# A change to a kernel

A Trainium2 kernel in raw Bass. Each change is traced through the code before it is run; then its result is given, and at the end why.

## The inputs

From the reference program:

~~~python
kernel_name = 'mk_sandwich_d2_jaxref_r8_e1bb50'
~~~

The reference program's inputs, by name, type and shape:

~~~text
L0_attn_data: float32 [2, 1024, 128]
L0_attn_W_qkv: float32 [128, 3072]
L0_attn_b_qkv: float32 [3072]
L0_attn_W_out: float32 [1024, 128]
L0_attn_b_out: float32 [128]
L0_ffn_enc_W: float32 [128, 256]
L0_ffn_enc_b: float32 [256]
L0_ffn_s2c_W: float32 [256, 64]
L0_ffn_s2c_b: float32 [64]
L0_ffn_rW1: float32 [64, 64]
L0_ffn_rb1: float32 [64]
L0_ffn_rW2: float32 [64, 8]
L0_ffn_rb2: float32 [8]
L0_ffn_We1: float32 [8, 64, 128]
L0_ffn_be1: float32 [8, 128]
L0_ffn_We2: float32 [8, 128, 64]
L0_ffn_be2: float32 [8, 64]
L0_ffn_c2s_W: float32 [64, 256]
L0_ffn_c2s_b: float32 [256]
L0_ffn_dec_W: float32 [256, 128]
L0_ffn_dec_b: float32 [128]
L0_ffn_ln_g: float32 [128]
L0_ffn_ln_b: float32 [128]
L1_attn_w_qkv: float32 [384, 128]
L1_attn_b_qkv: float32 [384]
L1_attn_w_o: float32 [128, 128]
L1_attn_b_o: float32 [128]
L1_ffn_Wr: float32 [128, 8]
L1_ffn_W1: float32 [8, 128, 512]
L1_ffn_b1: float32 [8, 512]
L1_ffn_W2: float32 [8, 512, 128]
L1_ffn_b2: float32 [8, 128]
~~~

## The kernel

This version passes the check below. Parts that the changes do not touch are left out, as marked.

~~~python
from contextlib import ExitStack
import concourse.bass as bass
from concourse import mybir
F32 = mybir.dt.float32
F32R = mybir.dt.float32r
BF16 = mybir.dt.bfloat16
ALU = mybir.AluOpType
ACT = mybir.ActivationFunctionType
X = mybir.AxisListType.X
P = 128
EPS = 1e-5
BANK = 512
TILES = BANK // P
LEAST = -3.0e38
HEADS, HD = 16, 64
PAIRS = HEADS // 2
RING = 4
# ... lines 18 to 24 stand in the diff
    if not (isinstance(value, int) and value <= 0):
        eng.wait_ge(sem, value)
class Chain:
    def __init__(self, eng, sem, before=0):
        self.eng, self.sem, self.before, self.n = eng, sem, before, 0
    def link(self, ins):
        ins.then_inc(self.sem, 1)
        self.n += 1
        self.eng.wait_ge(self.sem, self.before + self.n)
def embed(nc, m, s):
    with ExitStack() as ctx:
# ... lines 36 to 39 left out
        turned = [ctx.enter_context(nc.psum_tensor(f"em_turned{c}", [P, BANK], F32)) for c in range(4)]
        block = ctx.enter_context(nc.Block())
        @block.sync
        def _(sp):
            sp.dma_start(m.b_out[:, :], m.inputs["b_out_row"].unsqueeze(1)).then_inc(s["bias_loaded"], 16)
            for c in range(4):
                n, t0 = c // 2, (c % 2) * TILES
                sp.dma_start(m.x[:, c * TILES:(c + 1) * TILES, :],
# ... lines 48 to 58 left out
        def _(dve):
# ... lines 60 to 62 left out
            for c in range(4):
# ... lines 64 to 71 left out
                ch.link(nc.vector.reciprocal(rstd[:, c, :], rstd[:, c, :]))
# ... lines 73 to 76 left out
            for c in range(4):
                dve.wait_ge(s["em_hi"], c + 1)
                cols = slice(c * BANK, (c + 1) * BANK)
                nc.vector.tensor_tensor(m.xT_lo[:, cols], m.xT[:, cols], m.xT_hi[:, cols].bitcast(F32),
                                        ALU.subtract).then_inc(s["em_lo"], 1)
        @block.scalar
        def _(act):
# ... lines 84 to 88 left out
            for c in range(4):
                act.wait_ge(s["em_turned"], c + 1)
                cols = slice(c * BANK, (c + 1) * BANK)
                nc.scalar.copy(m.xT[:, cols], turned[c][:, :])
                nc.scalar.copy(m.xT_hi[:, cols], turned[c][:, :]).then_inc(s["em_hi"], 1)
# ... lines 94 to 101 left out
def attention(nc, m, s):
    with ExitStack() as ctx:
        def sb(name, shape, dt=F32):
            return ctx.enter_context(nc.sbuf_tensor(name, shape, dt))
        w_raw = sb("w_raw", [P, 2, P])
        w_hi = sb("w_hi", [P, 2, P], F32R)
        w_lo = sb("w_lo", [P, 2, P], F32R)
        w_v = sb("w_v", [P, P])
        w_out = sb("w_out", [P, P])
        b_qk = sb("b_qk", [P, 2])
        b_v = sb("b_v", [P, P])
        q_both = [[sb(f"q_both{b}{h}", [P, 1024], F32R) for h in range(2)] for b in range(2)]
        q_shift = [[sb(f"q_shift{b}{h}", [P, 1024], F32R) for h in range(2)] for b in range(2)]
        k_hi = [[sb(f"k_hi{b}{h}", [P, 1024], F32R) for h in range(2)] for b in range(2)]
        k_lo = [[sb(f"k_lo{b}{h}", [P, 1024], F32R) for h in range(2)] for b in range(2)]
        v = [sb(f"v{b}", [P, 8, P]) for b in range(2)]
        probs = [sb(f"probs{h}", [P, RING, 1024]) for h in range(2)]
        key_sum = [[sb(f"key_sum{b}{h}", [P, 1024]) for h in range(2)] for b in range(2)]
# ... lines 120 to 126 stand in the diff
        shared = [ctx.enter_context(nc.psum_tensor(f"shared{b}", [P, BANK], F32)) for b in range(2)]
        HALF = [slice(0, HD), slice(HD, P)]
        OTHER = [HALF[1], HALF[0]]
        SHIFT_ROW = [HD, 0]
        C = [slice(0, BANK), slice(BANK, 2 * BANK)]
        def order_of_uses(prev, nxt):
# ... lines 133 to 148 stand in the diff
                self.before, self.at = before, order_of_uses(prev, nxt)
            def bank(self, *name):
                return self.at[name] % 2
            def earlier(self, *name):
                return self.before + self.at[name] // 2
        PREP, POST = PREP_USES // 2, POST_USES // 2
        prologue = Uses(0, prev=False)
        def uses_in(p, n, first=False, last=False):
            if first:
                return Uses(PREP, prev=False)
            return Uses(2 * PREP + (p * 2 + n - 1) * (PREP + POST), nxt=not last)
        epilogue = Uses(2 * PREP + (2 * PAIRS - 2) * (PREP + POST) + POST, nxt=False)
        W = m.inputs["W_qkv"].rearrange("d (c n) -> d c n", c=3)
        B = m.inputs["b_qkv"].rearrange("(c n) -> n c", c=3)
        block = ctx.enter_context(nc.Block())
        @block.sync
        def _(sp):
            def load_pair(p):
                cols = bass.ts(p, P)
                sp.dma_start(w_raw[:, :, :], W[:, 0:2, cols]).then_inc(s["pair_loaded"], 16)
                sp.dma_start(w_v[:, :], W[:, 2, cols]).then_inc(s["pair_loaded"], 16)
# ... lines 170 to 188 stand in the diff
                wait(pe, s["shared_free"][u.bank(*name)], u.earlier(*name))
# ... lines 190 to 222 stand in the diff
                for c in range(2):
                    out = take(u, f"row{h}", c)
                    for t in range(TILES):
                        j = c * TILES + t
# ... lines 227 to 244 stand in the diff
                    wait(pe, s["raw_out_ready"], p * 2 + n)
                for c in range(2):
# ... lines 247 to 253 stand in the diff
                for c in range(2):
                    out = take(u, "sum", c)
                    for h in range(2):
                        last = nc.tensor.matmul(out[HALF[h], :], m.ones[:, HALF[h]], key_sum[n][h][:, C[c]],
                                                start=True, stop=True)
                    last.then_inc(s["shared_full"][u.bank("sum", c)], 1)
            def project_out(u, p, n):
                pe.wait_ge(s["w_out_loaded"], p * 16 + 16)
                pe.wait_ge(s["normalised"], p * 2 + n + 1)
                for c in range(2):
                    out = take(u, "proj", c)
                    nc.tensor.matmul(out[:, :], w_out[:, :], heads_out[:, C[c]], start=True, stop=True
                                     ).then_inc(s["shared_full"][u.bank("proj", c)], 1)
            def step(p, n, prepared, first=False, last=False):
# ... lines 268 to 304 stand in the diff
            with pe.Fori(1, PAIRS - 1) as p:
                u = step(p, 0, uses_in(p - 1, 1))
# ... lines 307 to 313 stand in the diff
        def _(act):
            def got(u, *name):
                act.wait_ge(s["shared_full"][u.bank(*name)], u.earlier(*name) + 1)
                return shared[u.bank(*name)]
            def leading(u, what, n):
                j = "qk".index(what)
                if what == "q":
                    places = [(q_both[n][0], 0, 0), (q_shift[n][0], 0, 0), (q_both[n][1], 1, 1), (q_shift[n][1], 1, 1)]
                else:
                    places = [(k_hi[n][0], 0, 0), (k_hi[n][0], 1, 0), (k_hi[n][1], 0, 1), (k_hi[n][1], 1, 1)]
                for c in range(2):
                    ps = got(u, what, c)
                    for to, half, h in places:
                        last = nc.scalar.activation(to[HALF[half], C[c]], ps[HALF[h], :], ACT.Identity,
                                                    bias=b_qk[HALF[h], j:j + 1])
                    last.then_inc(s["leading_ready"], 1)
            def shift_rows(u, h, n):
                r = SHIFT_ROW[h]
                for c in range(2):
# ... lines 333 to 338 stand in the diff
                    act.wait_ge(s["scores_ready"][h], st * 8 + kt + 1)
                    if kt >= RING or not first:
                        act.wait_ge(s["weighed"], st * 8 + kt - RING + 1)
                        act.wait_ge(s["keys_added"][h], st * 7 + (max(kt - RING, 1) if kt >= RING else kt + RING - 7))
                    nc.scalar.activation(probs[h][:, kt % RING, :], scores[h][:, :], ACT.Exp,
                                         scale=HD ** -0.5).then_inc(s["exp_done"][h], 1)
            def fetch_out(p, n):
                st = p * 2 + n
                act.wait_ge(s["weighed"], st * 8 + 8)
                wait(act, s["normalised"], st)
                nc.scalar.copy(raw_out[:, :], pv[:, :]).then_inc(s["raw_out_ready"], 1)
# ... lines 350 to 366 stand in the diff
            leading(prologue, "q", 0)
            leading(prologue, "k", 0)
            shift_rows(prologue, 0, 0)
            shift_rows(prologue, 1, 0)
            step(0, 0, first=True)
            step(0, 1)
            with act.Fori(1, PAIRS - 1) as p:
                step(p, 0)
                step(p, 1)
# ... lines 376 to 381 stand in the diff
                dve.wait_ge(s["shared_full"][u.bank(*name)], u.earlier(*name) + 1)
                return shared[u.bank(*name)]
            def done(u, *name):
                dve.wait_ge(s["shared_free"][u.bank(*name)], u.earlier(*name) + 1)
            def remainders(u, what, p, n):
                j = "qk".index(what)
                for c in range(2):
                    ps = got(u, what, c)
                    dve.wait_ge(s["leading_ready"], (p * 2 + n) * 4 + 2 * j + c + 1)
                    for h in range(2):
                        lead = (q_both if what == "q" else k_hi)[n][h][HALF[h], C[c]]
                        to = q_both[n][h][OTHER[h], C[c]] if what == "q" else k_lo[n][h][HALF[h], C[c]]
                        last = nc.vector.scalar_tensor_tensor(out=to, in0=ps[HALF[h], :], scalar=b_qk[HALF[h], j:j + 1],
                                                              in1=lead.bitcast(F32), op0=ALU.add, op1=ALU.subtract)
                    last.then_inc(s["shared_free"][u.bank(what, c)], 1)
            def values(u, n):
                bias = b_v[:, :].unsqueeze(1).broadcast_to([P, TILES, P])
                for j in range(2):
                    ps = got(u, "v", j)
                    nc.vector.tensor_tensor(v[n][:, j * TILES:(j + 1) * TILES, :],
                                            ps[:, :].rearrange("p (t d) -> p t d", t=TILES), bias, ALU.add
                                            ).then_inc(s["shared_free"][u.bank("v", j)], 1)
            def find_maxima(u, slot):
                for i in MAXIMA[slot]:
                    h, qt, kc = i // 16, i % 16 // 2, i % 2
                    ps = got(u, "max", i)
                    nc.vector.tensor_reduce(maxima[:, h, qt, kc:kc + 1], ps[:, :], X, ALU.max
                                            ).then_inc(s["shared_free"][u.bank("max", i)], 1)
                    if i % 16 == 15:
                        done(u, "max", i - 1)
# ... lines 412 to 424 stand in the diff
                for c in range(2):
                    ps = got(u, "proj", c)
                    y = m.yT[:, n * 1024 + c * BANK:n * 1024 + (c + 1) * BANK]
                    nc.vector.tensor_tensor(y, ps[:, :], y, ALU.add).then_inc(s["shared_free"][u.bank("proj", c)], 1)
            def split_weights(p):
                dve.wait_ge(s["pair_loaded"], p * 64 + 64)
                nc.vector.tensor_copy(w_hi[:, :, :], w_raw[:, :, :]).then_inc(s["w_hi_ready"], 1)
                dve.wait_ge(s["w_hi_ready"], p + 1)
                nc.vector.tensor_tensor(w_lo[:, :, :], w_raw[:, :, :], w_hi[:, :, :].bitcast(F32), ALU.subtract
                                        ).then_inc(s["w_split"], 1)
            def step(p, n, first=False, last=False):
# ... lines 436 to 444 stand in the diff
                    if kt == 0:
# ... lines 446 to 455 stand in the diff
            nc.vector.memset(m.yT[:, :], 0.0).then_inc(s["yT_clear"], 1)
            dve.wait_ge(s["yT_clear"], 1)
            nc.vector.tensor_scalar(m.yT[:, :], m.yT[:, :], m.b_out[:, 0:1], None, ALU.add)
            remainders(prologue, "q", 0, 0)
            remainders(prologue, "k", 0, 0)
            values(prologue, 0)
            for slot in MAXIMA:
                find_maxima(prologue, slot)
            step(0, 0, first=True)
            step(0, 1)
            with dve.Fori(1, PAIRS - 1) as p:
                step(p, 0)
# ... lines 468 to 474 stand in the diff
            for b in range(2):
                nc.gpsimd.memset(q_shift[b][0][OTHER[0], :].bitcast(F32), 0.0)
                nc.gpsimd.memset(q_shift[b][1][OTHER[1], :].bitcast(F32), 0.0)
                nc.gpsimd.memset(k_lo[b][0][OTHER[0], :].bitcast(F32), 0.0)
                last = nc.gpsimd.memset(k_lo[b][1][OTHER[1], :].bitcast(F32), 0.0)
            last.then_inc(s["cleared"], 1)
            pool.wait_ge(s["cleared"], 1)
            for b in range(2):
                for h in range(2):
                    r = SHIFT_ROW[h]
                    last = nc.gpsimd.memset(k_lo[b][h][r:r + 1, :].bitcast(F32), 1.0)
            last.then_inc(s["filled"], 1)
            def step(p, n, first=False):
                st = p * 2 + n
                for kt in range(1, 8):
                    for h in range(2):
                        pool.wait_ge(s["exp_done"][h], st * 8 + kt + 1)
                        if kt == 1:
                            if not (first or (isinstance(p, int) and p == 0)):
                                pool.wait_ge(s["normalised"], st - 1)
                            a = probs[h][:, 0, :]
                        else:
                            pool.wait_ge(s["keys_added"][h], st * 7 + kt - 1)
# ... lines 498 to 500 left out
            step(0, 0, first=True)
            step(0, 1)
            with pool.Fori(1, PAIRS) as p:
                step(p, 0)
                step(p, 1)
class Norms:
    def __init__(self, nc, chain, carrier, var_ready, root_ready, eps, stats, mv, rstd, i, each):
        self.nc, self.chain, self.var_ready, self.root_ready, self.eps = nc, chain, var_ready, root_ready, eps
        self.carrier = carrier
        self.stats, self.mv, self.rstd, self.done = stats, mv, rstd, i * each
    def norm(self, src, out):
# ... lines 512 to 520 left out
        self.done = self.done + 1
        dve.wait_ge(self.root_ready, self.done)
        self.chain.link(nc.vector.reciprocal(self.rstd[:, :], self.rstd[:, :]))
# ... lines 524 to 527 left out
    def root(self, act):
        self.done = self.done + 1
        act.wait_ge(self.var_ready, self.done)
# ... lines 531 to 534 left out
def pick_two(nc, ch, t, logits, bias, rank, weights_wanted, weights_ready, value):
# ... lines 536 to 544 left out
    def choose(values, best, chosen):
        ch.link(nc.vector.tensor_reduce(best[:, :], values, X, ALU.max))
        ch.link(nc.vector.tensor_tensor(t.score[:, :, :], values, wide(best), ALU.is_equal))
        ch.link(nc.vector.tensor_tensor(t.score[:, :, :], t.score[:, :, :], ranks, ALU.mult))
        ch.link(nc.vector.tensor_reduce(t.first[:, :], t.score[:, :, :], X, ALU.max))
        ch.link(nc.vector.tensor_tensor(chosen[:, :, :], t.score[:, :, :], wide(t.first), ALU.is_equal))
# ... lines 551 to 563 left out
def gating_buffers(sb, name):
    g = Buffers()
    g.logit, g.score, g.rest, g.chosen1, g.chosen2, g.gates = (
        sb(f"{name}_{what}", [P, TILES, EXPERTS]) for what in ("logit", "score", "rest", "chosen1", "chosen2", "gates"))
    g.best1, g.best2, g.first, g.gap, g.weight1, g.weight2 = (
        sb(f"{name}_{what}", [P, TILES]) for what in ("best1", "best2", "first", "gap", "weight1", "weight2"))
# ... lines 570 to 573 left out
def ffn0(nc, m, s):
    with ExitStack() as ctx:
        def sb(name, shape, dt=F32):
            return ctx.enter_context(nc.sbuf_tensor(name, shape, dt))
# ... lines 578 to 594 left out
        yT = sb("yT_chunk", [P, BANK])
        post = sb("post", [P, TILES, P])
        xn = sb("xn", [P, TILES, P])
        xT_hi, xT_lo = sb("xT_hi_chunk", [P, BANK], F32R), sb("xT_lo_chunk", [P, BANK], F32R)
        spikes = sb("spikes", [P, 2, BANK])
        cont = sb("cont", [P, BANK], F32R)
        router = sb("router", [M0, BANK])
        hidden = [sb(f"hidden{b}", [P, BANK]) for b in range(2)]
        part = sb("part", [P, TILES, M0])
        mixed = sb("mixed", [P, TILES, M0])
        gates_T = sb("gates_T", [EXPERTS, BANK])
        moe = sb("moe", [M0, BANK])
        decoded = sb("decoded", [P, TILES, P])
        xT2 = sb("xT2", [P, BANK])
        stats, mv, rstd = sb("stats0", [P, TILES, 6]), sb("mv0", [P, TILES, 2]), sb("rstd0", [P, TILES])
        g = gating_buffers(sb, "g0")
        def pb(name, shape):
            return ctx.enter_context(nc.psum_tensor(name, shape, F32))
        turned = pb("turned", [P, BANK])
        wide = pb("wide", [P, 2, BANK])
        narrow = pb("narrow", [P, BANK])
        small = pb("small", [P, BANK])
        hid = [pb(f"hid{b}", [P, BANK]) for b in range(2)]
        eout = pb("eout", [P, BANK])
# ... lines 619 to 624 left out
        def _(sp):
            def load(dst, src):
                sp.dma_start(dst, src).then_inc(s["f0_loaded"], 16)
# ... lines 628 to 656 left out
        def _(pe):
# ... lines 658 to 660 left out
            last.then_inc(s["qkv_turned"], 1)
            pe.wait_ge(s["f0_zeros"], 1)
            pe.wait_ge(s["f0_split"], 1)
            pe.wait_ge(s["qkv_T_ready"], 1)
            with pe.Fori(0, CHUNKS) as i:
# ... lines 666 to 691 left out
                for c in range(2):
                    cols = slice(c * P, (c + 1) * P)
# ... lines 694 to 751 left out
        def _(act):
            act.wait_ge(s["qkv_turned"], 1)
            nc.scalar.copy(qkv_T[:, :, :], turned[:, 0:3 * P].rearrange("p (c d) -> p c d", c=3)
                           ).then_inc(s["qkv_T_ready"], 1)
            with act.Fori(0, CHUNKS) as i:
                now = i + 1
                norms = Norms(nc, None, m.carrier, s["f0_var"], s["f0_root"], m.eps, stats, mv, rstd, i, NORMS0)
                nc.scalar.copy(yT[:, :], m.yT[:, bass.ts(i, BANK)]).then_inc(s["f0_yT"], 1)
# ... lines 760 to 762 left out
                nc.scalar.copy(xT_hi[:, :], turned[:, :]).then_inc(s["f0_xT_hi"], 1)
# ... lines 764 to 784 left out
                nc.scalar.copy(gates_T[:, :], small[0:EXPERTS, :]).then_inc(s["f0_gates_T"], 1)
                act.wait_ge(s["f0_moe_sum"], now)
                nc.scalar.copy(moe[:, :], narrow[0:M0, :]).then_inc(s["f0_moe"], 1)
# ... lines 788 to 797 left out
                nc.scalar.copy(xT2[:, :], turned[:, :]).then_inc(s["f0_xT2"], 1)
# ... lines 799 to 870 left out
def linear_attention(nc, m, s):
    with ExitStack() as ctx:
        w_raw = ctx.enter_context(nc.sbuf_tensor("wo_raw", [P, P], F32))
        w_ordered = ctx.enter_context(nc.sbuf_tensor("wo_ordered", [P, P], F32))
        w_T = ctx.enter_context(nc.sbuf_tensor("wo_T", [P, P], F32))
        same_head = ctx.enter_context(nc.sbuf_tensor("same_head", [P, HEADS1], F32))
        vk = ctx.enter_context(nc.sbuf_tensor("vk", [P, 2, P], F32))
        turned = ctx.enter_context(nc.psum_tensor("wo_turned", [P, P], F32))
# ... lines 879 to 882 left out
        def _(sp):
            sp.dma_start(w_raw[:, :], m.inputs["w_o1"]).then_inc(s["wo_loaded"], 16)
        @block.tensor
        def _(pe):
            for b in range(2):
# ... lines 888 to 890 left out
                last.then_inc(s["vk_summed"], 1)
            pe.wait_ge(s["wo_ordered"], 1)
            nc.tensor.transpose(turned[:, :], w_ordered[:, :], m.ident[:, :]).then_inc(s["wo_turned"], 1)
            pe.wait_ge(s["wo_ready"], 1)
            for b in range(2):
                pe.wait_ge(s["vk_masked"], b + 1)
                nc.tensor.matmul(mix[b][:, :], vk[:, b, :], w_T[:, :], start=True, stop=True).then_inc(s["mixed1"], 1)
        @block.scalar
        def _(act):
            act.wait_ge(s["wo_turned"], 1)
            nc.scalar.copy(w_T[:, :], turned[:, :]).then_inc(s["wo_ready"], 1)
        @block.vector
        def _(dve):
            dve.wait_ge(s["wo_loaded"], 16)
            nc.vector.tensor_copy(w_ordered[:, :].rearrange("p (d h) -> p d h", h=HEADS1),
                                  w_raw[:, :].rearrange("p (h d) -> p d h", h=HEADS1)).then_inc(s["wo_ordered"], 1)
            nc.vector.tensor_reduce(same_head[:, :], m.ident[:, :].rearrange("p (d h) -> p h d", h=HEADS1), X, ALU.add
                                    ).then_inc(s["same_head"], 1)
            dve.wait_ge(s["same_head"], 1)
            for b in range(2):
                dve.wait_ge(s["vk_summed"], b + 1)
                nc.vector.tensor_tensor(vk[:, b, :].rearrange("p (d h) -> p d h", h=HEADS1),
                                        vk_sum[b][:, :].rearrange("p (d h) -> p d h", h=HEADS1),
                                        same_head[:, :].unsqueeze(1).broadcast_to([P, DH1, HEADS1]), ALU.mult
                                        ).then_inc(s["vk_masked"], 1)
            for b in range(2):
                dve.wait_ge(s["mixed1"], b + 1)
                for c in range(2):
                    last = nc.vector.tensor_copy(m.mix[:, b * 2 + c, :], mix[b][:, :])
            last.then_inc(s["mix_ready"], 1)
# ... lines 921 to 924 left out
def ffn1(nc, m, s):
    with ExitStack() as ctx:
        def sb(name, shape, dt=F32):
            return ctx.enter_context(nc.sbuf_tensor(name, shape, dt))
# ... lines 929 to 938 left out
        xT = sb("xT1", [P, BANK])
        xT_hi, xT_lo = sb("xT_hi1", [P, BANK], F32R), sb("xT_lo1", [P, BANK], F32R)
        hidden = [sb(f"hidden1_{b}", [P, BANK]) for b in range(HC)]
        part = sb("part1", [P, TILES, P])
        mixed = sb("mixed1", [P, TILES, P])
# ... lines 944 to 946 left out
        def pb(name, shape):
            return ctx.enter_context(nc.psum_tensor(name, shape, F32))
# ... lines 949 to 951 left out
        eout = [pb(f"eout1_{b}", [P, BANK]) for b in range(2)]
# ... lines 953 to 958 left out
        def _(sp):
            for e in range(EXPERTS):
                sp.dma_start(w1_raw[:, e, :], m.inputs["W1"][e]).then_inc(s["w1_loaded"][e], 16)
                sp.dma_start(w2[:, e, :, :], m.inputs["W2"][e].rearrange("(c p) d -> p c d", p=P)).then_inc(s["w1_loaded"][e], 16)
            sp.dma_start(b1[:, :, :], m.inputs["b1"].rearrange("e (c p) -> p e c", p=P)).then_inc(s["f1_loaded"], 16)
            with sp.Fori(0, CHUNKS) as i:
                sp.wait_ge(s["f1_x_out"], i + 1)
                sp.dma_start(m.out_tiles[:, bass.ts(i, TILES), :], m.x[:, bass.ts(i, TILES), :]).then_inc(s["stored"], 16)
            sp.wait_ge(s["stored"], 16 * CHUNKS)
        @block.gpsimd
        def _(pool):
            for dst, src in ((bo[:, :], m.inputs["b_o1"].partition_broadcast(P)), (wr[:, :], m.inputs["Wr"]), (b2[:, :], m.inputs["b2"])):
# ... lines 971 to 973 left out
        def _(pe):
            pe.wait_ge(s["f1_small_loaded"], 48)
            pe.wait_ge(s["f1_loaded"], 16)
            with pe.Fori(0, CHUNKS) as i:
# ... lines 978 to 989 left out
                for t in range(TILES):
                    last = nc.tensor.matmul(logits[:, t, :], xT[:, t * P:(t + 1) * P], wr[:, :], start=True, stop=True)
                last.then_inc(s["f1_logits"], 1)
                def expert_hidden(e, c):
# ... lines 994 to 996 left out
                    cols = slice(c * P, (c + 1) * P)
                    nc.tensor.matmul(hid[c][:, :], w1_hi[:, e, cols], xT_hi[:, :], start=True, stop=False)
                    nc.tensor.matmul(hid[c][:, :], w1_hi[:, e, cols], xT_lo[:, :], start=False, stop=False)
                    nc.tensor.matmul(hid[c][:, :], w1_lo[:, e, cols], xT_hi[:, :], start=False, stop=True
# ... lines 1001 to 1009 left out
                for e in range(EXPERTS):
                    pe.wait_ge(s["w1_split"], e + 1)
# ... lines 1012 to 1028 left out
        def _(act):
            with act.Fori(0, CHUNKS) as i:
                now = i + 1
                norms = Norms(nc, None, m.carrier, s["f1_var"], s["f1_root"], m.eps, stats, mv, rstd, i, NORMS1)
                nc.scalar.copy(qT[:, :], m.qT[:, bass.ts(i, BANK)]).then_inc(s["f1_qT"], 1)
# ... lines 1034 to 1036 left out
                nc.scalar.copy(xT[:, :], turned[:, :])
                nc.scalar.copy(xT_hi[:, :], turned[:, :]).then_inc(s["f1_xT_hi"], 1)
# ... lines 1039 to 1048 left out
                nc.scalar.copy(gates_T[:, :], small[0:EXPERTS, :]).then_inc(s["f1_gates_T"], 1)
                norms.root(act)
        @block.vector
        def _(dve):
            for e in range(EXPERTS):
                dve.wait_ge(s["w1_loaded"][e], 32)
                nc.vector.tensor_copy(w1_hi[:, e, :], w1_raw[:, e, :]).then_inc(s["w1_hi_ready"], 1)
                dve.wait_ge(s["w1_hi_ready"], e + 1)
                nc.vector.tensor_tensor(w1_lo[:, e, :], w1_raw[:, e, :], w1_hi[:, e, :].bitcast(F32), ALU.subtract
                                        ).then_inc(s["w1_split"], 1)
            with dve.Fori(0, CHUNKS) as i:
# ... lines 1060 to 1071 left out
                nc.vector.tensor_tensor(xT_lo[:, :], turned[:, :], xT_hi[:, :].bitcast(F32), ALU.subtract
# ... lines 1073 to 1076 left out
                for e in range(EXPERTS):
                    gate = g.gates[:, :, e:e + 1].broadcast_to([P, TILES, P])
                    dve.wait_ge(s["f1_eout"], i * (EXPERTS * HC) + (e + 1) * HC)
                    to = part if e else mixed
                    nc.vector.tensor_tensor(to[:, :, :], eout_t[e % 2], gate, ALU.mult).then_inc(s["f1_part"], 1)
                    if e:
                        dve.wait_ge(s["f1_part"], i * EXPERTS + (e + 1))
                        ch.link(nc.vector.tensor_tensor(mixed[:, :, :], mixed[:, :, :], part[:, :, :], ALU.add))
# ... lines 1085 to 1094 left out
          "L1_attn_w_qkv", "L1_attn_b_qkv", "L1_attn_w_o", "L1_attn_b_o",
          "L1_ffn_Wr", "L1_ffn_W1", "L1_ffn_b1", "L1_ffn_W2", "L1_ffn_b2"]
SHORT = ["data", "W_qkv", "b_qkv", "W_out", "b_out_row", "enc_W", "enc_b", "s2c_W", "s2c_b", "rW1", "rb1", "rW2", "rb2",
         "We1", "be1", "We2", "be2", "c2s_W", "c2s_b", "dec_W", "dec_b", "ln_g", "ln_b",
         "w_qkv1", "b_qkv1", "w_o1", "b_o1", "Wr", "W1", "b1", "W2", "b2"]
SEMAPHORES = """
bias_loaded cleared em_dve em_hi em_lo em_sqrt em_turned em_var em_xn eps_ready f0_cont f0_cont_hi f0_cont_lo
f0_dec f0_dec_sum f0_decoded f0_dve f0_enc f0_enc2 f0_eout f0_gap f0_gates f0_gates_T f0_gates_turned
f0_hidden f0_hidden_sum f0_kv f0_kv_read f0_loaded f0_logits f0_mixed f0_moe f0_moe_sum f0_part f0_q f0_qT
f0_root f0_router f0_spikes f0_spikes2 f0_split f0_tanh f0_var f0_w_hi f0_weights f0_x2_turned f0_xT2 f0_xT_hi
# ... lines 1105 to 1113 stand in the diff
    m = Buffers()
    m.inputs = inputs
    m.out_tiles = out.rearrange("n (t p) d -> p (n t) d", p=P)
    with ExitStack() as ctx:
        def sb(name, shape, dt=F32):
            return ctx.enter_context(nc.sbuf_tensor(name, shape, dt))
        ctx.enter_context(nc.allow_non_contiguous_dma(reason="biases as columns"))
        s = {name: ctx.enter_context(nc.semaphore(name)) for name in SEMAPHORES}
        for name, count in SEMAPHORE_LISTS.items():
            s[name] = [ctx.enter_context(nc.semaphore(f"{name}{i}")) for i in range(count)]
        m.x = sb("x", [P, 16, P])
        m.xT = sb("xT", [P, 2048])
        m.xT_hi = sb("xT_hi", [P, 2048], F32R)
        m.xT_lo = sb("xT_lo", [P, 2048], F32R)
# ... lines 1128 to 1130 left out
        m.qT = m.xT
# ... lines 1132 to 1139 left out
def kernel(**inputs):
# ... lines 1141 to 1145 left out
    for name, short in zip(INPUTS, SHORT):
        a = _np.ascontiguousarray(inputs[name])
        arrays[f"in_{name}_dram"] = a
        args[short] = nc.dram_tensor(f"in_{name}_dram", a.shape, mybir.dt.from_np(a.dtype), kind="ExternalInput").ap()
    out = nc.dram_tensor("out_dram", (2, 1024, P), F32, kind="ExternalOutput").ap()
# ... lines 1151 to 1153 left out
~~~

## The check

Each version is built for the chip and then run in the instruction-level simulator with its race detector on. The run must end, and the outputs must be finite and agree with the reference within bounds. A version can fail by a data race, a semaphore race, a deadlock, NaN or inf, wrong values, a read of memory that it has not written, or a refusal by the build. The simulator fills memory that was never written with NaN and refuses most reads of bytes that still belong to an earlier tile.

## Change 1, to the kernel above

~~~diff
--- before.py
+++ after.py
@@ -18,7 +18,8 @@
 PREP_USES = 42
 POST_USES = 4
 STEP_USES = PREP_USES + POST_USES
-MAXIMA = {2: range(0, 4), 3: range(4, 11), 4: range(11, 18), 5: range(18, 25), 6: range(25, 32)}
+PIECES = 8
+MAXIMA = {3: range(0, 8), 4: range(8, 16), 5: range(16, 24), 6: range(24, 32)}
 class Buffers:
     pass
 def wait(eng, sem, value):
@@ -120,7 +121,11 @@
         maxima = sb("maxima", [P, 2, 8, 2])
         neg_max = sb("neg_max", [P, 2, 8], BF16)
         raw_out = sb("raw_out", [P, 1024])
+        row_sum = sb("row_sum", [P, 1024])
+        sum_cols = sb("sum_cols", [P, 2, 8])
+        inv_cols = sb("inv_cols", [P, 2, 8])
         inv_sum = sb("inv_sum", [P, 1024])
+        inv_dram = nc.dram_tensor("inv_sums", [2, 2, 1024], F32, kind="Internal").ap()
         heads_out = sb("heads_out", [P, 1024])
         scores = [ctx.enter_context(nc.psum_tensor(f"scores{h}", [P, 1024], F32)) for h in range(2)]
         pv = ctx.enter_context(nc.psum_tensor("pv", [P, 1024], F32))
@@ -133,16 +138,15 @@
             order = []
             if nxt:
                 order += [("q", 0), ("q", 1), ("k", 0), ("k", 1), ("v", 0), ("v", 1)]
-                order += [("max", i) for i in MAXIMA[2]]
             if prev:
                 order += [("sum", 0), ("sum", 1)]
             if nxt:
-                order += [("max", i) for i in MAXIMA[3]]
+                order += [("max", i) for slot in (3, 4, 5) for i in MAXIMA[slot]] + [("row0", 0), ("row0", 1)]
+                order += [("max", i) for i in MAXIMA[6]]
             if prev:
                 order += [("proj", 0), ("proj", 1)]
             if nxt:
-                order += [("max", i) for slot in (4, 5) for i in MAXIMA[slot]] + [("row0", 0), ("row0", 1)]
-                order += [("max", i) for i in MAXIMA[6]] + [("row1", 0), ("row1", 1)]
+                order += [("row1", 0), ("row1", 1)]
             return {name: k for k, name in enumerate(order)}
         class Uses:
             def __init__(self, before, prev=True, nxt=True):
@@ -170,19 +174,43 @@
                 sp.dma_start(b_qk[:, :], B[cols, 0:2]).then_inc(s["pair_loaded"], 16)
                 sp.dma_start(b_v[:, :], m.inputs["b_qkv"][bass.ds(p * P + 2 * HEADS * HD, P)].partition_broadcast(P)
                              ).then_inc(s["pair_loaded"], 16)
-            def pair(p, first=False, last=False):
+            def next_pair(p, first=False):
                 u = uses_in(p, 0, first=first)
-                if not last:
-                    sp.wait_ge(s["shared_free"][u.bank("v", 1)], u.earlier("v", 1) + 1)
-                    load_pair(p + 1)
+                sp.wait_ge(s["shared_free"][u.bank("v", 1)], u.earlier("v", 1) + 1)
+                load_pair(p + 1)
+            def out_weights(p, first=False):
                 if not first:
+                    u = uses_in(p, 0)
                     sp.wait_ge(s["shared_free"][u.bank("proj", 1)], u.earlier("proj", 1) + 1)
                 sp.dma_start(w_out[:, :], m.inputs["W_out"][bass.ts(p, P), :]).then_inc(s["w_out_loaded"], 16)
+            def invert(p, n, u):
+                st = p * 2 + n
+                for c in range(2):
+                    sp.wait_ge(s["shared_free"][u.bank("sum", c)], u.earlier("sum", c) + 1)
+                for h in range(2):
+                    sp.dma_start(sum_cols[:, h, :], row_sum[h * HD:h * HD + 1, :].rearrange("o (p j) -> o p j", j=8)
+                                 ).then_inc(s["sum_cols_ready"], 16)
+                sp.wait_ge(s["inverted"], st + 1)
+                sp.dma_start(inv_dram[n].rearrange("h (p j) -> p h j", j=8), inv_cols[:, :, :]
+                             ).then_inc(s["inv_stored"], 16)
+                sp.wait_ge(s["inv_stored"], st * 16 + 16)
+                wait(sp, s["normalised"], st)
+                for h in range(2):
+                    sp.dma_start(inv_sum[HALF[h], :], inv_dram[n, h].partition_broadcast(HD)
+                                 ).then_inc(s["inv_sum_ready"], 16)
             load_pair(0)
-            pair(0, first=True)
+            out_weights(0, first=True)
+            next_pair(0, first=True)
+            invert(0, 0, uses_in(0, 1))
             with sp.Fori(1, PAIRS - 1) as p:
-                pair(p)
-            pair(PAIRS - 1, last=True)
+                next_pair(p)
+                invert(p - 1, 1, uses_in(p, 0))
+                out_weights(p)
+                invert(p, 0, uses_in(p, 1))
+            invert(PAIRS - 2, 1, uses_in(PAIRS - 1, 0))
+            out_weights(PAIRS - 1)
+            invert(PAIRS - 1, 0, uses_in(PAIRS - 1, 1, last=True))
+            invert(PAIRS - 1, 1, epilogue)
         @block.tensor
         def _(pe):
             def take(u, *name):
@@ -190,33 +218,33 @@
                 return shared[u.bank(*name)]
             def read(u, *name):
                 pe.wait_ge(s["shared_free"][u.bank(*name)], u.earlier(*name) + 1)
-            def project_qk(u, what, p, n):
+            def project_qk(u, what, c, p, n):
                 j = "qk".index(what)
                 pe.wait_ge(s["w_split"], p + 1)
-                for c in range(2):
-                    out = take(u, what, c)
-                    cols = slice(n * 1024 + c * BANK, n * 1024 + (c + 1) * BANK)
-                    nc.tensor.matmul(out[:, :], w_hi[:, j, :], m.xT_hi[:, cols], start=True, stop=False)
-                    nc.tensor.matmul(out[:, :], w_hi[:, j, :], m.xT_lo[:, cols], start=False, stop=False)
-                    nc.tensor.matmul(out[:, :], w_lo[:, j, :], m.xT_hi[:, cols], start=False, stop=True
-                                     ).then_inc(s["shared_full"][u.bank(what, c)], 1)
-            def project_v(u, n):
-                for j in range(2):
-                    out = take(u, "v", j)
-                    for t in range(TILES):
-                        tok = n * 1024 + (j * TILES + t) * P
-                        last = nc.tensor.matmul(out[:, t * P:(t + 1) * P], m.xT[:, tok:tok + P], w_v[:, :],
-                                                start=True, stop=True)
-                    last.then_inc(s["shared_full"][u.bank("v", j)], 1)
-            def find_maxima(u, slot, n):
-                if slot == 2:
+                out = take(u, what, c)
+                cols = slice(n * 1024 + c * BANK, n * 1024 + (c + 1) * BANK)
+                nc.tensor.matmul(out[:, :], w_hi[:, j, :], m.xT_hi[:, cols], start=True, stop=False)
+                nc.tensor.matmul(out[:, :], w_hi[:, j, :], m.xT_lo[:, cols], start=False, stop=False)
+                nc.tensor.matmul(out[:, :], w_lo[:, j, :], m.xT_hi[:, cols], start=False, stop=True
+                                 ).then_inc(s["shared_full"][u.bank(what, c)], 1)
+            def project_v(u, j, n):
+                out = take(u, "v", j)
+                for t in range(TILES):
+                    tok = n * 1024 + (j * TILES + t) * P
+                    last = nc.tensor.matmul(out[:, t * P:(t + 1) * P], m.xT[:, tok:tok + P], w_v[:, :],
+                                            start=True, stop=True)
+                last.then_inc(s["shared_full"][u.bank("v", j)], 1)
+            def find_maxima(u, slot, place, n):
+                if slot not in MAXIMA:
+                    return
+                if slot == 3 and place == 0:
                     for c in range(2):
                         read(u, "k", c)
-                for i in MAXIMA[slot]:
-                    h, qt, kc = i // 16, i % 16 // 2, i % 2
-                    out = take(u, "max", i)
-                    nc.tensor.matmul(out[:, :], q_both[n][h][:, qt * P:(qt + 1) * P], k_hi[n][h][:, C[kc]],
-                                     start=True, stop=True).then_inc(s["shared_full"][u.bank("max", i)], 1)
+                i = MAXIMA[slot][place]
+                h, qt, kc = i // 16, i % 16 // 2, i % 2
+                out = take(u, "max", i)
+                nc.tensor.matmul(out[:, :], q_both[n][h][:, qt * P:(qt + 1) * P], k_hi[n][h][:, C[kc]],
+                                 start=True, stop=True).then_inc(s["shared_full"][u.bank("max", i)], 1)
             def shift_row(u, h, p, n):
                 pe.wait_ge(s["neg_max_ready"], (p * 2 + n) * 2 + h + 1)
                 r = SHIFT_ROW[h]
@@ -227,18 +255,19 @@
                         last = nc.tensor.matmul(out[r:r + 1, t * P:(t + 1) * P], neg_max[:, h, j:j + 1],
                                                 m.ident_bf[:, :], start=True, stop=True)
                     last.then_inc(s["shared_full"][u.bank(f"row{h}", c)], 1)
-            def score(p, n, kt, prepared):
-                for h in range(2):
-                    if kt == 0:
-                        for c in range(2):
-                            read(prepared, f"row{h}", c)
-                    wait(pe, s["exp_done"][h], (p * 2 + n) * 8 + kt)
-                    for w, q, start in ((k_hi, q_both, True), (k_lo, q_shift, False)):
-                        for c in range(2):
-                            last = nc.tensor.matmul(scores[h][:, C[c]], w[n][h][:, kt * P:(kt + 1) * P],
-                                                    q[n][h][:, C[c]], start=start, stop=not start)
-                    last.then_inc(s["scores_ready"][h], 1)
-            def weigh(p, n, kt):
+            def score(p, n, kt, h, prepared, between):
+                if kt == 0:
+                    for c in range(2):
+                        read(prepared, f"row{h}", c)
+                wait(pe, s["exp_done"][h], (p * 2 + n) * 8 + kt)
+                for part, (w, q, start) in enumerate(((k_hi, q_both, True), (k_lo, q_shift, False))):
+                    for c in range(2):
+                        last = nc.tensor.matmul(scores[h][:, C[c]], w[n][h][:, kt * P:(kt + 1) * P],
+                                                q[n][h][:, C[c]], start=start, stop=not start)
+                    if part == 1:
+                        last.then_inc(s["scores_ready"][h], 1)
+                    between(h * 2 + part)
+            def weigh(p, n, kt, between):
                 for h in range(2):
                     pe.wait_ge(s["exp_done"][h], (p * 2 + n) * 8 + kt + 1)
                 if kt == 0:
@@ -247,7 +276,10 @@
                     for h in range(2):
                         last = nc.tensor.matmul(pv[HALF[h], C[c]], v[n][:, kt, HALF[h]],
                                                 probs[h][:, kt % RING, C[c]], start=kt == 0, stop=kt == 7)
-                last.then_inc(s["weighed"], 1)
+                    if c == 1:
+                        last.then_inc(s["weighed"], 1)
+                    between(4 + 2 * c)
+                    between(5 + 2 * c)
             def sum_rows(u, p, n):
                 for h in range(2):
                     pe.wait_ge(s["keys_added"][h], (p * 2 + n + 1) * 7)
@@ -268,37 +300,43 @@
                 u = uses_in(p, n, first, last)
                 before, after = (p - 1 + n, 1 - n), (p + n, 1 - n)
                 for kt in range(8):
-                    score(p, n, kt, prepared)
+                    def between(place):
+                        if not last:
+                            find_maxima(u, kt, place, after[1])
+                    if kt == 6 and not last:
+                        shift_row(u, 0, *after)
+                    score(p, n, kt, 0, prepared, between)
+                    if kt < 2 and not last:
+                        project_qk(u, "qk"[kt], 0, *after)
+                    if kt == 2 and not last:
+                        project_v(u, 0, after[1])
+                    score(p, n, kt, 1, prepared, between)
+                    if kt == 2 and not last:
+                        project_v(u, 1, after[1])
                     if kt > 0:
-                        weigh(p, n, kt - 1)
+                        weigh(p, n, kt - 1, between)
                     elif not first:
-                        weigh(*before, 7)
-                    if kt == 3 and not first:
+                        weigh(*before, 7, between)
+                    if kt < 2 and not last:
+                        project_qk(u, "qk"[kt], 1, *after)
+                    if kt == 2 and not first:
                         sum_rows(u, *before)
-                    if kt == 4 and not first:
+                    if kt == 7 and not first:
                         project_out(u, *before)
-                    if last:
-                        continue
-                    if kt == 0:
-                        project_qk(u, "q", *after)
-                    if kt == 1:
-                        project_qk(u, "k", *after)
-                        project_v(u, after[1])
-                    if kt in MAXIMA:
-                        find_maxima(u, kt, after[1])
-                    if kt == 5:
-                        shift_row(u, 0, *after)
-                    if kt == 7:
+                    if kt == 7 and not last:
                         shift_row(u, 1, *after)
                 return u
             pe.wait_ge(s["filled"], 1)
-            project_qk(prologue, "q", 0, 0)
-            project_qk(prologue, "k", 0, 0)
-            project_v(prologue, 0)
-            for slot in (2, 3, 4, 5):
-                find_maxima(prologue, slot, 0)
-            shift_row(prologue, 0, 0, 0)
-            find_maxima(prologue, 6, 0)
+            for what in "qk":
+                for c in range(2):
+                    project_qk(prologue, what, c, 0, 0)
+            for j in range(2):
+                project_v(prologue, j, 0)
+            for slot in MAXIMA:
+                if slot == 6:
+                    shift_row(prologue, 0, 0, 0)
+                for place in range(PIECES):
+                    find_maxima(prologue, slot, place, 0)
             shift_row(prologue, 1, 0, 0)
             u = step(0, 0, prologue, first=True)
             step(0, 1, u)
@@ -307,7 +345,7 @@
                 step(p, 1, u)
             u = step(PAIRS - 1, 0, uses_in(PAIRS - 2, 1))
             step(PAIRS - 1, 1, u, last=True)
-            weigh(PAIRS - 1, 1, 7)
+            weigh(PAIRS - 1, 1, 7, lambda place: None)
             sum_rows(epilogue, PAIRS - 1, 1)
             project_out(epilogue, PAIRS - 1, 1)
         @block.scalar
@@ -333,6 +371,11 @@
                     ps = got(u, f"row{h}", c)
                     nc.scalar.copy(q_shift[n][h][r:r + 1, C[c]], ps[r:r + 1, :]
                                    ).then_inc(s["shared_free"][u.bank(f"row{h}", c)], 1)
+            def fetch_sums(u, p, n):
+                wait(act, s["sum_cols_ready"], (p * 2 + n) * 32)
+                for c in range(2):
+                    ps = got(u, "sum", c)
+                    nc.scalar.copy(row_sum[:, C[c]], ps[:, :]).then_inc(s["shared_free"][u.bank("sum", c)], 1)
             def exponentials(p, n, kt, first):
                 st = p * 2 + n
                 for h in range(2):
@@ -350,17 +393,19 @@
             def step(p, n, first=False, last=False):
                 u = uses_in(p, n, first, last)
                 for kt in range(8):
+                    if kt == 6 and not last:
+                        shift_rows(u, 0, 1 - n)
                     exponentials(p, n, kt, first)
                     if kt == 0 and not first:
                         fetch_out(p - 1 + n, 1 - n)
+                    if kt == 2 and not first:
+                        fetch_sums(u, p - 1 + n, 1 - n)
                     if last:
                         continue
                     if kt == 0:
                         leading(u, "q", 1 - n)
                     if kt == 1:
                         leading(u, "k", 1 - n)
-                    if kt == 5:
-                        shift_rows(u, 0, 1 - n)
                     if kt == 7:
                         shift_rows(u, 1, 1 - n)
             act.wait_ge(s["filled"], 1)
@@ -376,6 +421,7 @@
             step(PAIRS - 1, 0)
             step(PAIRS - 1, 1, last=True)
             fetch_out(PAIRS - 1, 1)
+            fetch_sums(epilogue, PAIRS - 1, 1)
         @block.vector
         def _(dve):
             def got(u, *name):
@@ -412,13 +458,15 @@
                         done(u, "max", i)
                         nc.vector.tensor_reduce(neg_max[:, h, :], maxima[:, h, :, :], X, ALU.max, negate=True
                                                 ).then_inc(s["neg_max_ready"], 1)
-            def normalise(u, p, n):
-                for c in range(2):
-                    ps = got(u, "sum", c)
-                    nc.vector.reciprocal(inv_sum[:, C[c]], ps[:, :]).then_inc(s["shared_free"][u.bank("sum", c)], 1)
-                for c in range(2):
-                    done(u, "sum", c)
-                dve.wait_ge(s["raw_out_ready"], p * 2 + n + 1)
+            def invert(p, n):
+                st = p * 2 + n
+                dve.wait_ge(s["sum_cols_ready"], st * 32 + 32)
+                wait(dve, s["inv_stored"], st * 16)
+                nc.vector.reciprocal(inv_cols[:, :, :], sum_cols[:, :, :]).then_inc(s["inverted"], 1)
+            def normalise(p, n):
+                st = p * 2 + n
+                dve.wait_ge(s["inv_sum_ready"], st * 32 + 32)
+                dve.wait_ge(s["raw_out_ready"], st + 1)
                 nc.vector.tensor_tensor(heads_out[:, :], raw_out[:, :], inv_sum[:, :], ALU.mult
                                         ).then_inc(s["normalised"], 1)
             def add_projection(u, n):
@@ -436,9 +484,13 @@
                 u = uses_in(p, n, first, last)
                 before, after = (p - 1 + n, 1 - n), (p + n, 1 - n)
                 for kt in range(8):
-                    if kt == 3 and not first:
-                        normalise(u, *before)
                     if kt == 4 and not first:
+                        invert(*before)
+                    if kt in MAXIMA and not last:
+                        find_maxima(u, kt)
+                    if kt == 6 and not first:
+                        normalise(*before)
+                    if kt == 7 and not first:
                         add_projection(u, before[1])
                     if last:
                         continue
@@ -446,10 +498,9 @@
                         remainders(u, "q", *after)
                     if kt == 1:
                         remainders(u, "k", *after)
+                    if kt == 2:
                         values(u, after[1])
-                    if kt in MAXIMA:
-                        find_maxima(u, kt)
-                    if kt == 5 and n == 0 and not (isinstance(p, int) and p == PAIRS - 1):
+                    if kt == 7 and n == 0 and not (isinstance(p, int) and p == PAIRS - 1):
                         split_weights(p + 1)
             split_weights(0)
             dve.wait_ge(s["bias_loaded"], 16)
@@ -468,7 +519,8 @@
                 step(p, 1)
             step(PAIRS - 1, 0)
             step(PAIRS - 1, 1, last=True)
-            normalise(epilogue, PAIRS - 1, 1)
+            invert(PAIRS - 1, 1)
+            normalise(PAIRS - 1, 1)
             add_projection(epilogue, 1)
         @block.gpsimd
         def _(pool):
@@ -1105,9 +1157,9 @@
 f0_xT_lo f0_x_turned f0_xn f0_xn2 f0_yT f0_y_turned f0_zeros f1_attended f1_bias f1_dve f1_eout f1_gap
 f1_gates f1_gates_T f1_gates_turned f1_hidden f1_hidden_sum f1_loaded f1_logits f1_part f1_qT f1_root
 f1_small_loaded f1_var f1_weights f1_xT_hi f1_xT_lo f1_x_out f1_x_turned f1_xn filled ident0 ident_ready
-leading_ready mix_ready mixed1 neg_max_ready normalised pair_loaded qkv_T_ready qkv_turned raw_out_ready
-same_head stored vk_masked vk_summed w1_hi_ready w1_split w_hi_ready w_out_loaded w_split weighed wo_loaded
-wo_ordered wo_ready wo_turned yT_clear
+inv_stored inv_sum_ready inverted leading_ready mix_ready mixed1 neg_max_ready normalised pair_loaded
+qkv_T_ready qkv_turned raw_out_ready same_head stored sum_cols_ready vk_masked vk_summed w1_hi_ready w1_split
+w_hi_ready w_out_loaded w_split weighed wo_loaded wo_ordered wo_ready wo_turned yT_clear
 """.split()
 SEMAPHORE_LISTS = {'x_loaded': 4, 'shared_free': 2, 'shared_full': 2, 'exp_done': 2, 'scores_ready': 2, 'keys_added': 2, 'w1_loaded': 8}
 def build(nc, inputs, out):
~~~

### Trace

1. The diff, in order.
   - `MAXIMA` loses slot 2; each slot now has 8 pieces, and `PIECES = 8`.
   - New SBUF: `row_sum` (4 KiB per partition), `sum_cols` and `inv_cols` (64 B each). New DRAM: `inv_dram`.
   - `order_of_uses` reorders the `shared` uses.
   - The SP program is split into `next_pair`, `out_weights` and `invert`, with semaphores `sum_cols_ready`, `inverted`, `inv_stored`, `inv_sum_ready`.
   - PE: projections and maxima are cut into pieces, those of the maxima called through `between`; `sum_rows` moves to kt 2, `project_out` to kt 7, `shift_row` 0 to the start of kt 6.
   - ACT: `fetch_sums` is added, and `shift_rows` 0 moves.
   - DVE: `invert` and a new `normalise`; `values` moves to kt 2 and `split_weights` to kt 7.
   - The four names are added to `SEMAPHORES`.

2. Do the use counts agree with the constants? With both halves: 6 + 2 + 24 + 2 + 8 + 2 + 2 = 46 = `STEP_USES`. Without prev, 42, and with prev alone, 4. All are even, so bank parity holds across steps. Bases per bank: prologue 0, step (0,0) 21, step (0,1) 42, step (1,0) 65, step (7,1) 42 + 14·23 = 364, epilogue 366. These agree.

3. Does PE issue in that order? kt 0 gives q0, q1; kt 1 gives k0, k1; kt 2 gives v0, v1, then the sums. At kt 3, score h0 calls places 0,1, score h1 calls 2,3, and weigh calls 4,5 then 6,7: max 0..7. kt 4 gives 8..15 and kt 5 gives 16..23. kt 6 begins with row0 and then 24..31. kt 7 gives proj, then row1. `between` is redefined each trip and called inside that trip, so it sees the right kt. The prologue puts row0 before slot 6. The order matches exactly.

4. Could the interleaving break accumulation? scores take 4 banks, pv 2, shared 2: eight in all. The inserted matmuls go to shared banks while open groups sit in scores or pv. The Trainium skill's PSUM page confines what a starting matmul clears to its own bank and quadrants, so the open groups keep their bits.

5. Reads before writes in the maxima: `if slot == 3 and place == 0` waits for both k frees. DVE releases k after `leading_ready` and after its own q remainders. That wait formerly sat on slot 2 and has moved with the first maximum. `neg_max` h0 comes after max 15 (slot 4), before row0 at kt 6; h1 comes after max 31, before row1.

6. The reciprocal route, st = 0 in step (0,1). PE sums at kt 2; ACT copies each bank to all partitions of `row_sum` and increments `shared_free`. SP waits for both banks, then issues two DMAs from rows 0 and 64, making `sum_cols_ready` 32. DVE waits for `st * 32 + 32` = 32, writes `inv_cols`, `inverted` = 1. SP stores, waits 16 on `inv_stored`, then broadcasts two halves; `inv_sum_ready` reaches 32 and `normalise` runs. For st = 7: 256, 8, 128, 256. For st = 15: 512, 16, 256, 512. Partial DMA counts cannot satisfy a wait early: each pair is waited to the full total before the next pair is issued.

7. Index mapping: `sum_cols[p,h,j]` is sum h at query 8p + j; the store writes `inv_dram[n,h,8p+j]`; the broadcast fills the 64 partitions of head h. `heads_out` gets the right factor.

8. Reuse of the new buffers.
   - `row_sum`: ACT waits `sum_cols_ready` ≥ st·32 before overwriting.
   - `sum_cols`: SP passed `inverted` ≥ st in the previous invert.
   - `inv_cols`: DVE waits `inv_stored` ≥ st·16.
   - `inv_sum`: SP waits `normalised` ≥ st.
   - `inv_dram[n]`: could the store for st overtake broadcasts of st−2? In invert st−1, SP waited `normalised` ≥ st−1, meaning normalise st−2 had run, and that had waited the full `inv_sum_ready`. It is ordered.

9. Older buffers whose waits moved. `heads_out` is rewritten only after the previous `add_projection` got both proj banks. `key_sum[n]` is rewritten by the pool after `normalised` ≥ st−1; the chain from `normalise` back through SP and ACT reaches the PE sum matmul, so removing the DVE `got(u, "sum")` leaves it covered. `v[1 - n]` is written after the v matmul, which follows `weigh(*before, 7)` on PE; the tensor page says matmuls complete in program order. The `done(u, "sum")` waits are gone with the DVE producer of `inv_sum`; `inv_sum_ready` replaces them.

10. Is there a cycle? PE kt 3 needs sum0 freed by ACT after exponentials 2, whose scores PE issued at kt 2. DVE kt 4 waits for SP, which needs those sums and, at n = 0, only the v release from DVE kt 2. PE kt 6 needs row0 freed by ACT before its exponentials 6, matching PE's row-before-score order. PE kt 7 `project_out` needs DVE's `normalise`, which follows max 24..31 already issued at kt 6. row1 then needs proj freed by DVE kt 7. At kt 0, q0 is taken between the scores of h0 and h1; its bank's previous use is row1, and ACT releases that in the previous step without any later PE work. No cycle.

11. SP order in a middle trip p = 3: load pair 4 after v of step (3,0); invert (2,1) in step (3,0); out_weights 3 after proj 1 of that step; invert (3,0) in step (3,1). DVE `split_weights(4)` at kt 7 of step (3,0) needs pair 4, issued well before. Ends: p = 6 loads pair 7; the tail inverts (6,1), loads w_out 7, then inverts (7,0) and (7,1) with the last and epilogue bases. `w_out` p is loaded before step (p,1) kt 7 reads it.

12. Legality: ACT reads PSUM fp32 and writes SBUF; reciprocal runs SBUF to SBUF on DVE; no DMA touches PSUM. The source `[1, 128, 8]` takes its partition from dim 0, and the destination is `[128, 8]`; both hold 1024 elements and carry their partitions in dim 0. Whether the builder accepts unequal ranks the Trainium skill does not say. About 4.1 KiB of SBUF is added; the full total has unprinted lines, and the printed attention and global tensors sum well below the usable space.

13. Forecast: counts, order and reuse all close. The riskiest new access is the DRAM bounce through `inv_dram`; `sp.wait_ge(s["inv_stored"], st * 16 + 16)` closes its read after write, and `normalised` closes its reuse. The residual doubt is a builder objection to the DMA shapes. A pass is expected.

Verdict before the run: it passes the check (chance of passing: 86 in 100).

### Result

The version passed the check.

## Why change 1 passed

A near version deadlocked:

~~~text
DeadlockException: Deadlock detected!
simulate(): machine quiescent with 33 timeline(s) still parked — deadlock:
  core 0 I-2214: parked on SemWait { wait: SyncWait { sync_type: semaphore, id: 219, ant_name: Some("scores_ready0"), wait_mode: sem_ge_imm, wait_value: Some(7), wait_reg: None }, receive_overhead_ns: 4 }
  core 0 I-224: parked on SemWait { wait: SyncWait { sync_type: semaphore, id: 213, ant_name: Some("shared_free0"), wait_mode: sem_ge_imm, wait_value: Some(46), wait_reg: None }, receive_overhead_ns: 0 }
[cut]
~~~

From that version to this one:

~~~diff
--- before.py
+++ after.py
@@ -394,4 +394,6 @@
                 u = uses_in(p, n, first, last)
                 for kt in range(8):
+                    if kt == 6 and not last:
+                        shift_rows(u, 0, 1 - n)
                     exponentials(p, n, kt, first)
                     if kt == 0 and not first:
@@ -405,6 +407,4 @@
                     if kt == 1:
                         leading(u, "k", 1 - n)
-                    if kt == 6:
-                        shift_rows(u, 0, 1 - n)
                     if kt == 7:
                         shift_rows(u, 1, 1 - n)
~~~

The tightest place is kt 6. PE issues `shift_row(u, 0, *after)` and then `score(p, n, kt, 0, prepared, between)`. Inside that score, `between(0)` takes max 24 after the first two matmuls, before `last.then_inc(s["scores_ready"][h], 1)`. Max 24 follows row0 c0 in the same `shared` bank, so `take` needs ACT to have copied row0 out. In step (0,0) max 24 is use 32, so the wait is 21 + 16 = 37.

The passing code calls `shift_rows(u, 0, 1 - n)` before `exponentials(p, n, kt, first)`, so ACT frees row0 without needing any kt 6 score.

The near version called it after the exponentials. ACT then waited for `scores_ready0` at 0·8 + 6 + 1 = 7, the printed value of I-2214, while PE, ahead of that increment, waited for row0's bank. The printed `shared_free0` wait for 46 is likely SP's `invert(0, 0, uses_in(0, 1))`: 42 + 3 + 1 for sum 0, a later victim. PE's own wait is likely among the lines cut.

The rule comes from the code: a release must not follow, on its engine, a wait that needs the work blocked on that release.

On a chip. No chip run of this version is shown, and a pass in the simulator leaves that open.

The trace in hindsight. Step 10 decided it: "row0 freed by ACT before its exponentials 6, matching PE's row-before-score order". It names the ordering the near version lacked, though it does not spell out that max 24 sits ahead of the `scores_ready` increment; step 3 supplies only that 24..31 follow row0. The pass settles the doubt in steps 12 and 13 about the DMA shapes: the builder took them. Step 12's space remark rested partly on unprinted lines, and the build found room.

To carry over. When pieces of other work are slipped between a matmul group and its semaphore increment, check that the engine freeing the banks those pieces take does so before it waits for that increment.
